# Tensor-engine warm-up matmuls, earlier start of the first Gram product, and a reordered last-tile tail with a merged final output copy

A Trainium2 kernel in raw Bass, reviewed for correctness before it was run.

## The reference

~~~python
import numpy as np
import jax
import jax.numpy as jnp
def _softmax(x, axis=-1):
    return jax.nn.softmax(x, axis=axis)
def _gelu(x):
    return jax.nn.gelu(x, approximate=True)
def _silu(x):
    return jax.nn.silu(x)
def _sigmoid(x):
    return jax.nn.sigmoid(x)
def _layernorm(x, axis=-1, eps=1e-05):
    m = jnp.mean(x, axis=axis, keepdims=True)
    v = jnp.var(x, axis=axis, keepdims=True)
    return (x - m) / jnp.sqrt(v + eps)
def _scatter_add(tgt, idx, src, axis=0):
    return tgt.at[idx].add(src)
def _segment_sum(src, seg, n):
    return jax.ops.segment_sum(src, seg, n)
kernel_name = 'mk_dlrm_tower_d1_rec_r8_8aba16'
def setup_inputs(seed: int=0):
    np.random.seed(seed)
    _w = jnp.asarray
    def _rec_inputs():
        import jax
        import jax.numpy as jnp
        _tk = jax.random.key(seed)
        ids = jnp.stack([jax.random.randint(jax.random.fold_in(_tk, 200 + f), (512,), 0, v, jnp.int32) for f, v in enumerate([125000, 12500, 1250, 1000, 1000, 12500, 1250, 12500, 1250, 12500, 1250, 1000, 1000, 12500, 1250, 12500, 1000, 1000, 1250, 1000, 1000, 1250, 12500, 1000, 12500, 1000])], axis=1)
        tbl_0 = 0.05 * jax.random.normal(jax.random.fold_in(_tk, 500 + 0), (125000, 128), jnp.float32)
        tbl_1 = 0.05 * jax.random.normal(jax.random.fold_in(_tk, 500 + 1), (12500, 128), jnp.float32)
        tbl_2 = 0.05 * jax.random.normal(jax.random.fold_in(_tk, 500 + 2), (1250, 128), jnp.float32)
        tbl_3 = 0.05 * jax.random.normal(jax.random.fold_in(_tk, 500 + 3), (1000, 128), jnp.float32)
        tbl_4 = 0.05 * jax.random.normal(jax.random.fold_in(_tk, 500 + 4), (1000, 128), jnp.float32)
        tbl_5 = 0.05 * jax.random.normal(jax.random.fold_in(_tk, 500 + 5), (12500, 128), jnp.float32)
        tbl_6 = 0.05 * jax.random.normal(jax.random.fold_in(_tk, 500 + 6), (1250, 128), jnp.float32)
        tbl_7 = 0.05 * jax.random.normal(jax.random.fold_in(_tk, 500 + 7), (12500, 128), jnp.float32)
        tbl_8 = 0.05 * jax.random.normal(jax.random.fold_in(_tk, 500 + 8), (1250, 128), jnp.float32)
        tbl_9 = 0.05 * jax.random.normal(jax.random.fold_in(_tk, 500 + 9), (12500, 128), jnp.float32)
        tbl_10 = 0.05 * jax.random.normal(jax.random.fold_in(_tk, 500 + 10), (1250, 128), jnp.float32)
        tbl_11 = 0.05 * jax.random.normal(jax.random.fold_in(_tk, 500 + 11), (1000, 128), jnp.float32)
        tbl_12 = 0.05 * jax.random.normal(jax.random.fold_in(_tk, 500 + 12), (1000, 128), jnp.float32)
        tbl_13 = 0.05 * jax.random.normal(jax.random.fold_in(_tk, 500 + 13), (12500, 128), jnp.float32)
        tbl_14 = 0.05 * jax.random.normal(jax.random.fold_in(_tk, 500 + 14), (1250, 128), jnp.float32)
        tbl_15 = 0.05 * jax.random.normal(jax.random.fold_in(_tk, 500 + 15), (12500, 128), jnp.float32)
        tbl_16 = 0.05 * jax.random.normal(jax.random.fold_in(_tk, 500 + 16), (1000, 128), jnp.float32)
        tbl_17 = 0.05 * jax.random.normal(jax.random.fold_in(_tk, 500 + 17), (1000, 128), jnp.float32)
        tbl_18 = 0.05 * jax.random.normal(jax.random.fold_in(_tk, 500 + 18), (1250, 128), jnp.float32)
        tbl_19 = 0.05 * jax.random.normal(jax.random.fold_in(_tk, 500 + 19), (1000, 128), jnp.float32)
        tbl_20 = 0.05 * jax.random.normal(jax.random.fold_in(_tk, 500 + 20), (1000, 128), jnp.float32)
        tbl_21 = 0.05 * jax.random.normal(jax.random.fold_in(_tk, 500 + 21), (1250, 128), jnp.float32)
        tbl_22 = 0.05 * jax.random.normal(jax.random.fold_in(_tk, 500 + 22), (12500, 128), jnp.float32)
        tbl_23 = 0.05 * jax.random.normal(jax.random.fold_in(_tk, 500 + 23), (1000, 128), jnp.float32)
        tbl_24 = 0.05 * jax.random.normal(jax.random.fold_in(_tk, 500 + 24), (12500, 128), jnp.float32)
        tbl_25 = 0.05 * jax.random.normal(jax.random.fold_in(_tk, 500 + 25), (1000, 128), jnp.float32)
        _rk = jax.random.fold_in(_tk, 7)
        r_dense_features = -0.000520686 + 1.00062 * jax.random.normal(jax.random.fold_in(_rk, 101), (512, 128), jnp.float32)
        W_top1 = 0.0405887 * jax.random.normal(jax.random.fold_in(_tk, 801), (607, 512), jnp.float32)
        W_top2 = 0.0441942 * jax.random.normal(jax.random.fold_in(_tk, 802), (512, 256), jnp.float32)
        W_top3 = 0.0625 * jax.random.normal(jax.random.fold_in(_tk, 803), (256, 1), jnp.float32)
        b_top1 = jnp.zeros((512,), jnp.float32)
        b_top2 = jnp.zeros((256,), jnp.float32)
        return (r_dense_features, ids, tbl_0, tbl_1, tbl_2, tbl_3, tbl_4, tbl_5, tbl_6, tbl_7, tbl_8, tbl_9, tbl_10, tbl_11, tbl_12, tbl_13, tbl_14, tbl_15, tbl_16, tbl_17, tbl_18, tbl_19, tbl_20, tbl_21, tbl_22, tbl_23, tbl_24, tbl_25, W_top1, b_top1, W_top2, b_top2, W_top3)
    r_dense_features, ids, tbl_0, tbl_1, tbl_2, tbl_3, tbl_4, tbl_5, tbl_6, tbl_7, tbl_8, tbl_9, tbl_10, tbl_11, tbl_12, tbl_13, tbl_14, tbl_15, tbl_16, tbl_17, tbl_18, tbl_19, tbl_20, tbl_21, tbl_22, tbl_23, tbl_24, tbl_25, W_top1, b_top1, W_top2, b_top2, W_top3 = _rec_inputs()
    def _L0_rec_setup():
        import jax, jax.numpy as jnp
        import numpy as np
        F = 26
        B, D = (2048, 128)
        _IU0, _IU1 = np.triu_indices(F + 1, k=1)
        _IU0 = jnp.asarray(_IU0)
        _IU1 = jnp.asarray(_IU1)
        key = jax.random.key(seed)
        k1, k2 = jax.random.split(key)
        dense_features = jax.random.normal(k1, (B, D), dtype=jnp.float32)
        sparse_features = jax.random.normal(k2, (B, F, D), dtype=jnp.float32)
        return {'dense_features': dense_features, 'sparse_features': sparse_features}
    _L0_rec_all = _L0_rec_setup()
    _L0_rec_in = {k: v for k, v in _L0_rec_all.items() if k in ()}
    del _L0_rec_all
    return {'r_dense_features': r_dense_features, 'ids': ids, 'tbl_0': tbl_0, 'tbl_1': tbl_1, 'tbl_2': tbl_2, 'tbl_3': tbl_3, 'tbl_4': tbl_4, 'tbl_5': tbl_5, 'tbl_6': tbl_6, 'tbl_7': tbl_7, 'tbl_8': tbl_8, 'tbl_9': tbl_9, 'tbl_10': tbl_10, 'tbl_11': tbl_11, 'tbl_12': tbl_12, 'tbl_13': tbl_13, 'tbl_14': tbl_14, 'tbl_15': tbl_15, 'tbl_16': tbl_16, 'tbl_17': tbl_17, 'tbl_18': tbl_18, 'tbl_19': tbl_19, 'tbl_20': tbl_20, 'tbl_21': tbl_21, 'tbl_22': tbl_22, 'tbl_23': tbl_23, 'tbl_24': tbl_24, 'tbl_25': tbl_25, 'W_top1': W_top1, 'b_top1': b_top1, 'W_top2': W_top2, 'b_top2': b_top2, 'W_top3': W_top3}
def reference(r_dense_features, ids, tbl_0, tbl_1, tbl_2, tbl_3, tbl_4, tbl_5, tbl_6, tbl_7, tbl_8, tbl_9, tbl_10, tbl_11, tbl_12, tbl_13, tbl_14, tbl_15, tbl_16, tbl_17, tbl_18, tbl_19, tbl_20, tbl_21, tbl_22, tbl_23, tbl_24, tbl_25, W_top1, b_top1, W_top2, b_top2, W_top3):
    import jax
    import jax.numpy as jnp
    def _L0_rec_ref(dense_features, sparse_features):
        import jax, jax.numpy as jnp
        import numpy as np
        F = 26
        B, D = (2048, 128)
        _IU0, _IU1 = np.triu_indices(F + 1, k=1)
        _IU0 = jnp.asarray(_IU0)
        _IU1 = jnp.asarray(_IU1)
        combined = jnp.concatenate([dense_features[:, None, :], sparse_features], axis=1)
        interactions = jnp.einsum('bfd,bgd->bfg', combined, combined)
        interactions_flat = interactions[:, _IU0, _IU1]
        return jnp.concatenate([dense_features, interactions_flat], axis=1)
    e = jnp.stack([tbl_0[ids[:, 0]], tbl_1[ids[:, 1]], tbl_2[ids[:, 2]], tbl_3[ids[:, 3]], tbl_4[ids[:, 4]], tbl_5[ids[:, 5]], tbl_6[ids[:, 6]], tbl_7[ids[:, 7]], tbl_8[ids[:, 8]], tbl_9[ids[:, 9]], tbl_10[ids[:, 10]], tbl_11[ids[:, 11]], tbl_12[ids[:, 12]], tbl_13[ids[:, 13]], tbl_14[ids[:, 14]], tbl_15[ids[:, 15]], tbl_16[ids[:, 16]], tbl_17[ids[:, 17]], tbl_18[ids[:, 18]], tbl_19[ids[:, 19]], tbl_20[ids[:, 20]], tbl_21[ids[:, 21]], tbl_22[ids[:, 22]], tbl_23[ids[:, 23]], tbl_24[ids[:, 24]], tbl_25[ids[:, 25]]], axis=1)
    z = _L0_rec_ref(r_dense_features, e)
    z = z.reshape(z.shape[0], -1)
    h = jnp.concatenate([z, r_dense_features], axis=1)
    h = jnp.maximum(h @ W_top1 + b_top1, 0.0)
    h = jnp.maximum(h @ W_top2 + b_top2, 0.0)
    y = h @ W_top3
    return y
_drawn_inputs = setup_inputs
def setup_inputs(seed=0):
    import zlib
    import numpy as np
    out = dict(_drawn_inputs(seed))
    spreads = {'b_top1': (0.0, 0.1), 'b_top2': (0.0, 0.1)}
    factors = {}
    for name, (base, spread) in spreads.items():
        noise = np.random.default_rng([zlib.crc32(name.encode()), seed]).standard_normal(out[name].shape)
        drawn = base * np.exp(spread * noise) if base else spread * noise
        out[name] = jnp.asarray(drawn.astype(out[name].dtype))
    for name, factor in factors.items():
        out[name] = (out[name] * factor).astype(out[name].dtype)
    return out
~~~

## The kernel before

This version passed the check below.

~~~python
from contextlib import ExitStack
import concourse.bass as bass
from concourse import mybir
from concourse.alu_op_type import AluOpType as ALU
F32 = mybir.dt.float32
F32R = mybir.dt.float32r
I32 = mybir.dt.int32
ACT = mybir.ActivationFunctionType
P = 128
QUAD = 32
RING = 3
EXTRA_TURNS = 2
ACT_TILES = 1
class Plan:
    EARLY = 8
    LATE = ((2, 0), (2, 1))
    ROWS = 1000
    def __init__(self, table_rows, tiles):
        small = [f for f, rows in enumerate(table_rows) if rows == self.ROWS]
        self.by_product = small[:self.EARLY + len(self.LATE)]
        self.first = [0] * self.EARLY + [first for first, _ in self.LATE]
        assert len(self.by_product) == len(self.first)
        assert [p for _, p in self.LATE] == sorted(p for _, p in self.LATE)
        always = [f for f in range(len(table_rows)) if f not in self.by_product]
        n_by_first = sorted(range(len(self.first)), key=lambda n: -self.first[n])
        tables = always + [self.by_product[n] for n in n_by_first]
        self.slots = [0] + [1 + f for f in tables]
        self.slot = [1 + tables.index(f) for f in self.by_product]
        self.gathered = [tables[:len(always) + sum(first > t for first in self.first)] for t in range(tiles)]
        self.n = len(self.slots)
        self.steps = (self.n - 1) // 2
        assert self.n % 2 == 1
        self.per_block = next(f for f in range(self.n, 0, -1) if self.n % f == 0 and f * self.steps <= P)
        self.blocks = self.n // self.per_block
    def pair_row(self, f, g):
        a, b = sorted((self.slots[f], self.slots[g]))
        return P + a * self.n - a * (a + 1) // 2 + (b - a - 1)
def build_tower(nc, plan, dense_t, gather_ids, product_ids, tables, w_pairs, W_top1, W_top2,
                b1_cols, b2_cols, w3_cols, out):
    D, B = dense_t.shape
    N1, N2 = W_top2.shape
    NT = B // P
    NE, NP = plan.EARLY, len(plan.by_product)
    NG = [len(tables_of_tile) for tables_of_tile in plan.gathered]
    row_at = [sum(NG[:t]) for t in range(NT + 1)]
    NV = plan.n
    K, FB, NBLK = plan.steps, plan.per_block, plan.blocks
    PB = FB * K
    KR = next(k for k in range(P, 0, -1) if plan.ROWS % k == 0)
    KT = plan.ROWS // KR
    KV = KT - ACT_TILES
    PER_BANK = 512 // P
    NB = [-(-n // PER_BANK) for n in NG]
    C1, C2 = N1 // P, N2 // P
    HALF = QUAD // 2
    assert ACT_TILES >= 1 and D == P and NV <= QUAD and KT * KR == plan.ROWS and HALF * NV <= 512 and C1 == 4
    turns = [[("turn", t, k) for k in range(NB[t])] for t in range(NT)]
    early = []
    ahead = [item for tile in turns for item in tile][:NB[0] + EXTRA_TURNS]
    for n in range(NE):
        early.append(("lookup", n))
        if n >= 1 and ahead:
            early.append(ahead.pop(0))
    early += ahead
    late = [[NE + x for x, (_, phase) in enumerate(plan.LATE) if phase == t] for t in range(NT)]
    def steps(t):
        left = [item for item in turns[t + 1] if item not in early] if t + 1 < NT else []
        made = [("lookup", n) for n in late[t]]
        return left[:2], [("pairs", t)] + left[2:3], made + left[3:]
    order = list(early)
    for t in range(NT):
        for part in steps(t):
            order += part
    banks = [m % 4 if m < len(early) else m % 2 for m in range(len(order))]
    emptied = [max([x for x in range(m) if banks[x] == banks[m]], default=-1) + 1 for m in range(len(order))]
    def looked_up(n):
        return order.index(("lookup", n)) + 1
    def vectors(t):
        needed = [("turn", t, NB[t] - 1)] + [("lookup", n) for n in range(NP) if plan.first[n] <= t]
        return max([order.index(item) + 1 for item in needed] + [len(early)])
    def paired(t):
        return order.index(("pairs", t)) + 1
    with ExitStack() as ctx:
        def sb(name, shape, dt=F32):
            return ctx.enter_context(nc.sbuf_tensor(name, shape, dt))
        def ps(name, shape):
            return ctx.enter_context(nc.psum_tensor(name, shape, F32))
        def sem(name):
            return ctx.enter_context(nc.semaphore(name))
        ids_g = sb("ids_g", [P, row_at[NT]], I32)
        ids_p = sb("ids_p", [KR, RING, B], I32)
        raw = sb("raw", [KR, RING, KT * D])
        high = sb("high", [KR, RING, KT * D], F32R)
        low = sb("low", [KR, RING, KT * D], F32R)
        onehot = sb("onehot", [KR, 2 * KT, B], F32R)
        row_int = sb("row_int", [P, KT], I32)
        row_no = sb("row_no", [P, KT])
        minus_row_no = sb("minus_row_no", [P, KT])
        distance = sb("distance", [KR, B])
        ident = sb("ident", [P, P])
        rows = sb("rows", [P, row_at[NT], D])
        dense = sb("dense", [D, B])
        vecs = sb("vecs", [D, B, NV])
        grid = sb("grid", [P, 2, NV + K, QUAD])
        packed = sb("packed", [P, 2, NBLK * PB])
        pairs = sb("pairs", [PB, 2, NBLK, P])
        wp = sb("wp", [PB, NBLK, N1])
        wd_ab = sb("wd_ab", [D, 2, N1])
        w2 = sb("w2", [P, C1, N2])
        w3 = sb("w3", [P, C2])
        b1 = sb("b1", [P, C1])
        b2 = sb("b2", [P, C2])
        h1 = sb("h1", [P, 2, C1, P])
        h2 = sb("h2", [P, 2, C2, P])
        y = sb("y", [1, B])
        turned = [ps(f"turned{k}", [P, 512]) for k in range(2)]
        gram = [ps(f"gram{k}", [P, 2, 512]) for k in range(2)]
        topA = ps("topA", [P, 512])
        topB = ps("topB", [P, 512])
        bank = [(turned + [topA, topB])[k] for k in banks]
        ids_g_in = sem("ids_g_in")
        table_in = [sem(f"table_in{n}") for n in range(NP)]
        dense_in = sem("dense_in")
        wp_in = sem("wp_in")
        wd_in = sem("wd_in")
        small_in = sem("small_in")
        rows_in = [[sem(f"rows_in{t}_{k}") for k in range(NB[t])] for t in range(NT)]
        out_done = sem("out_done")
        ident_zeroed = sem("ident_zeroed")
        gram_zeroed = sem("gram_zeroed")
        ident_ready = sem("ident_ready")
        iota_done = sem("iota_done")
        row_no_ready = sem("row_no_ready")
        high_ready = sem("high_ready")
        low_ready = sem("low_ready")
        onehot_dve = sem("onehot_dve")
        onehot_act = sem("onehot_act")
        distance_ready = sem("distance_ready")
        hot_used = sem("hot_used")
        bank_full = sem("bank_full")
        bank_copied = sem("bank_copied")
        dense_ready = sem("dense_ready")
        gram_ready = sem("gram_ready")
        grid_turned = sem("grid_turned")
        grid_ready = sem("grid_ready")
        packed_ready = sem("packed_ready")
        l1a = sem("l1a")
        l1b = sem("l1b")
        h1a_ready = sem("h1a_ready")
        h1b_ready = sem("h1b_ready")
        l2_done = sem("l2_done")
        h2_ready = sem("h2_ready")
        l3_done = sem("l3_done")
        y_ready = sem("y_ready")
        block = ctx.enter_context(nc.Block())
        @block.sync
        def _(sp):
            def table(n):
                if n >= RING:
                    sp.wait_ge(low_ready, n - RING + 1)
                    sp.wait_ge(onehot_dve, (n - RING + 1) * KV)
                    sp.wait_ge(onehot_act, (n - RING + 1) * ACT_TILES)
                sp.dma_start(raw[:, n % RING, :], tables[plan.by_product[n]].rearrange(
                    "(p k) d -> p (k d)", k=KT)).then_inc(table_in[n], 16)
                sp.dma_start(ids_p[:, n % RING, :], product_ids[n:n + 1, :].to_broadcast([KR, B])).then_inc(table_in[n], 16)
            def load_weights():
                sp.dma_start(wp[:, :, :], w_pairs).then_inc(wp_in, 16)
                sp.dma_start(w2[:, :, :], W_top2.rearrange("(c p) n -> p c n", p=P)).then_inc(small_in, 16)
                sp.dma_start(w3[:, :], w3_cols).then_inc(small_in, 16)
                sp.dma_start(b1[:, :], b1_cols).then_inc(small_in, 16)
                sp.dma_start(b2[:, :], b2_cols).then_inc(small_in, 16)
            sp.dma_start(ids_g[:, :], gather_ids).then_inc(ids_g_in, 16)
            for n in range(NE):
                table(n)
            sp.dma_start(dense[:, :], dense_t).then_inc(dense_in, 16)
            sp.dma_start(wd_ab[:, 0, :], W_top1[0:D, :]).then_inc(wd_in, 16)
            sp.dma_start(wd_ab[:, 1, :], W_top1[W_top1.shape[0] - D:, :]).then_inc(wd_in, 16)
            load_weights()
            for n in range(NE, NP):
                table(n)
            sp.wait_ge(y_ready, NT)
            sp.dma_start(out, y[:, :]).then_inc(out_done, 16)
            sp.wait_ge(out_done, 16)
        @block.gpsimd
        def _(pool):
            pool.iota(row_int[:, :], pattern=[[1, KT]], base=0, channel_multiplier=KT).then_inc(iota_done, 1)
            pool.memset(ident[:, :], 0.0).then_inc(ident_zeroed, 1)
            pool.wait_ge(ident_zeroed, 1)
            pool.affine_select(out=ident[:, :], in_=ident[:, :], compare_op=ALU.not_equal, fill=1.0, base=0,
                               pattern=[[-1, P]], channel_multiplier=1).then_inc(ident_ready, 1)
            pool.wait_ge(ids_g_in, 16)
            for t in range(NT):
                for s, f in enumerate(plan.gathered[t]):
                    at = row_at[t] + s
                    pool.indirect_dma_start(
                        rows[:, at, :], None, tables[f],
                        bass.IndirectOffsetOnAxis(ap=ids_g[:, at:at + 1], axis=0),
                    ).then_inc(rows_in[t][s // PER_BANK], 16)
        @block.scalar
        def _(act):
            def split_high(n):
                act.wait_ge(table_in[n], 32)
                if n >= RING:
                    act.wait_ge(bank_full, looked_up(n - RING))
                act.activation(high[:, n % RING, :], raw[:, n % RING, :], ACT.Copy).then_inc(high_ready, 1)
            def compare(n):
                first = P * plan.first[n]
                if n >= 2:
                    act.wait_ge(bank_full, looked_up(n - 2))
                for x in range(ACT_TILES):
                    made = n * ACT_TILES + x
                    k = KV + x
                    if made:
                        act.wait_ge(onehot_act, made)
                    act.activation(distance[:, first:B], ids_p[:, n % RING, first:B], ACT.Abs,
                                   bias=minus_row_no[0:KR, k:k + 1]).then_inc(distance_ready, 1)
                    act.wait_ge(distance_ready, made + 1)
                    act.activation(onehot[:, (n % 2) * KT + k, first:B], distance[:, first:B], ACT.Relu,
                                   bias=1.0, scale=-1.0).then_inc(onehot_act, 1)
            copied = [0]
            def copy_bank(item):
                m = copied[0]
                copied[0] += 1
                act.wait_ge(bank_full, m + 1)
                if item[0] == "lookup":
                    first = P * plan.first[item[1]]
                    dst, src = vecs[:, first:B, plan.slot[item[1]]], bank[m][:, first:B]
                elif item[0] == "pairs":
                    t = item[1]
                    if t >= 2:
                        act.wait_ge(l1b, t - 1)
                    dst = pairs[:, t % 2, :, :]
                    src = bank[m][0:PB, 0:NBLK * P].rearrange("p (k b) -> p k b", k=NBLK)
                else:
                    _, t, k = item
                    s = PER_BANK * k
                    n = min(PER_BANK, NG[t] - s)
                    dst = vecs[:, t * P:(t + 1) * P, 1 + s:1 + s + n].rearrange("d b s -> d s b")
                    src = bank[m][:, 0:n * P].rearrange("d (s b) -> d s b", s=n)
                act.activation(dst, src, ACT.Copy).then_inc(bank_copied, 1)
            def relu1(t):
                if t == 0:
                    act.wait_ge(small_in, 64)
                act.wait_ge(l1a, t + 1)
                if t >= 2:
                    act.wait_ge(l2_done, t - 1)
                for c in (0, 1):
                    act.activation(h1[:, t % 2, c, :], topA[:, c * P:(c + 1) * P], ACT.Relu,
                                   bias=b1[:, c:c + 1]).then_inc(h1a_ready, 1)
            def relu2(t):
                act.wait_ge(l2_done, t + 1)
                if t >= 2:
                    act.wait_ge(l3_done, t - 1)
                for c in range(C2):
                    act.activation(h2[:, t % 2, c, :], topA[:, 256 + c * P:256 + (c + 1) * P], ACT.Relu,
                                   bias=b2[:, c:c + 1]).then_inc(h2_ready, 1)
            split_high(0)
            act.wait_ge(row_no_ready, 2)
            compare(0)
            split_high(1)
            compare(1)
            for item in early:
                copy_bank(item)
                if item[0] == "lookup" and item[1] + 2 < NE:
                    split_high(item[1] + 2)
                    compare(item[1] + 2)
            for n in late[0]:
                split_high(n)
                compare(n)
            for t in range(NT):
                before_pairs, before_layer1, after = steps(t)
                for item in before_pairs + before_layer1:
                    copy_bank(item)
                relu1(t)
                for n in late[t + 1] if t + 1 < NT else []:
                    split_high(n)
                    compare(n)
                for item in after:
                    copy_bank(item)
                relu2(t)
        @block.vector
        def _(dve):
            for k in range(2):
                dve.memset(gram[k][:, :, :], 0.0).then_inc(gram_zeroed, 1)
            dve.wait_ge(iota_done, 1)
            dve.tensor_copy(row_no[:, :], row_int[:, :]).then_inc(row_no_ready, 1)
            dve.wait_ge(row_no_ready, 1)
            dve.tensor_scalar(minus_row_no[:, :], row_no[:, :], -1.0, None, ALU.mult).then_inc(row_no_ready, 1)
            def compare(n, k):
                if n >= 2:
                    dve.wait_ge(hot_used, (n - 2) * KV + k + 1)
                first = P * plan.first[n]
                dve.tensor_scalar(onehot[:, (n % 2) * KT + k, first:B], ids_p[:, n % RING, first:B], row_no[0:KR, k:k + 1], None,
                                  ALU.is_equal).then_inc(onehot_dve, 1)
            def prepare(n):
                dve.wait_ge(table_in[n], 32)
                compare(n, 0)
                dve.wait_ge(high_ready, n + 1)
                if n >= RING:
                    dve.wait_ge(bank_full, looked_up(n - RING))
                dve.tensor_tensor(low[:, n % RING, :], raw[:, n % RING, :], high[:, n % RING, :].bitcast(F32),
                                  ALU.subtract).then_inc(low_ready, 1)
                for k in range(1, KV):
                    compare(n, k)
            for n in range(NE):
                prepare(n)
            dve.wait_ge(dense_in, 16)
            dve.tensor_copy(vecs[:, :, 0], dense[:, :]).then_inc(dense_ready, 1)
            dve.wait_ge(wd_in, 32)
            dve.tensor_tensor(wd_ab[:, 0, :], wd_ab[:, 0, :], wd_ab[:, 1, :], ALU.add).then_inc(dense_ready, 1)
            def make_grid(t):
                dve.wait_ge(gram_ready, t + 1)
                if t >= 2:
                    dve.wait_ge(bank_full, paired(t - 2))
                src = gram[t % 2][:, :, 0:HALF * NV].rearrange("f k (c g) -> f g k c", g=NV)
                dve.transpose(grid[:, t % 2, 0:NV, :].rearrange("b g (k c) -> b g k c", k=2), src)\
                   .then_inc(grid_turned, 1)
                dve.wait_ge(grid_turned, t + 1)
                dve.tensor_copy(grid[:, t % 2, NV:NV + K, NV - K:NV],
                                grid[:, t % 2, 0:K, NV - K:NV]).then_inc(grid_ready, 1)
                dve.wait_ge(grid_ready, t + 1)
                one = grid[:, t % 2, 1, 0:1]
                diagonals = bass.AP(tensor=one.tensor, offset=one.offset,
                                    ap=[list(one.ap[0]), [QUAD + 1, NV], [QUAD, K]])
                dve.tensor_copy(packed[:, t % 2, :].rearrange("b (f k) -> b f k", k=K), diagonals)\
                   .then_inc(packed_ready, 1)
            def relu1(t):
                if t == 0:
                    dve.wait_ge(small_in, 64)
                dve.wait_ge(l1b, t + 1)
                if t >= 2:
                    dve.wait_ge(l2_done, t - 1)
                for c in (2, 3):
                    dve.tensor_scalar(h1[:, t % 2, c, :], topB[:, (c - 2) * P:(c - 1) * P], b1[:, c:c + 1], 0.0,
                                      ALU.add, ALU.max).then_inc(h1b_ready, 1)
            def copy_y(t):
                dve.wait_ge(l3_done, t + 1)
                dve.tensor_copy(y[0:1, t * P:(t + 1) * P], topB[0:1, 256:256 + P]).then_inc(y_ready, 1)
            for n in late[0]:
                prepare(n)
            for t in range(NT):
                if t >= 1:
                    copy_y(t - 1)
                make_grid(t)
                relu1(t)
                for n in late[t + 1] if t + 1 < NT else []:
                    prepare(n)
            copy_y(NT - 1)
        @block.tensor
        def _(pe):
            filled = [0]
            def fill_bank(item):
                m = filled[0]
                filled[0] += 1
                if emptied[m]:
                    pe.wait_ge(bank_copied, emptied[m])
                dst = bank[m]
                if item[0] == "lookup":
                    n = item[1]
                    cols = slice(P * plan.first[n], B)
                    for k in range(KT):
                        if k < KV:
                            pe.wait_ge(onehot_dve, n * KV + k + 1)
                        else:
                            pe.wait_ge(onehot_act, n * ACT_TILES + k - KV + 1)
                        if k == 0:
                            pe.wait_ge(high_ready, n + 1)
                        hot = onehot[:, (n % 2) * KT + k, cols]
                        pe.matmul(dst[:, cols], high[:, n % RING, k * D:(k + 1) * D], hot, start=(k == 0), stop=False)
                        if k == 0:
                            pe.wait_ge(low_ready, n + 1)
                        last = pe.matmul(dst[:, cols], low[:, n % RING, k * D:(k + 1) * D], hot, start=False,
                                         stop=(k == KT - 1))
                        if k < KV:
                            last.then_inc(hot_used, 1)
                elif item[0] == "pairs":
                    t = item[1]
                    pe.wait_ge(packed_ready, t + 1)
                    for k in range(NBLK):
                        last = pe.transpose(dst[0:PB, k * P:(k + 1) * P], packed[:, t % 2, k * PB:(k + 1) * PB],
                                            ident[:, :])
                else:
                    _, t, k = item
                    s, n = PER_BANK * k, min(PER_BANK, NG[t] - PER_BANK * k)
                    pe.wait_ge(rows_in[t][k], 16 * n)
                    for x in range(n):
                        last = pe.transpose(dst[:, x * P:(x + 1) * P], rows[:, row_at[t] + s + x, :], ident[:, :])
                last.then_inc(bank_full, 1)
            def make_gram(t):
                pe.wait_ge(bank_copied, vectors(t))
                if t == 0:
                    pe.wait_ge(dense_ready, 2)
                    pe.wait_ge(gram_zeroed, 2)
                if t >= 2:
                    pe.wait_ge(grid_turned, t - 1)
                for c in range(QUAD):
                    if c == HALF and t >= 1:
                        layer3(t - 1)
                    for i in range(4):
                        b = t * P + QUAD * i + c
                        col = (c % HALF) * NV
                        last = pe.matmul(gram[t % 2][QUAD * i:QUAD * i + NV, c // HALF, col:col + NV],
                                         vecs[:, b, 0:NV], vecs[:, b, 0:NV], start=True, stop=True)
                last.then_inc(gram_ready, 1)
            def chunk(c):
                return (topA, topB)[c // 2][:, (c % 2) * P:(c % 2 + 1) * P]
            def layer1_dense(t):
                if t >= 1:
                    pe.wait_ge(h2_ready, C2 * t)
                    pe.wait_ge(y_ready, t)
                for c in range(C1):
                    pe.matmul(chunk(c), wd_ab[:, 0, c * P:(c + 1) * P], dense[:, t * P:(t + 1) * P],
                              start=(c % 2 == 0), stop=False, skip_group_check=True)
            def layer1_pairs(t):
                if t == 0:
                    pe.wait_ge(wp_in, 16)
                pe.wait_ge(bank_copied, paired(t))
                for c in range(C1):
                    for k in range(NBLK):
                        last = pe.matmul(chunk(c), wp[:, k, c * P:(c + 1) * P], pairs[:, t % 2, k, :], start=False,
                                         stop=(k == NBLK - 1), skip_group_check=True)
                    if c == 1:
                        last.then_inc(l1a, 1)
                last.then_inc(l1b, 1)
            def layer2(t):
                pe.wait_ge(h1a_ready, 2 * (t + 1))
                for c in range(C1):
                    if c == 2:
                        pe.wait_ge(h1b_ready, 2 * (t + 1))
                    for c2 in range(C2):
                        last = pe.matmul(topA[:, 256 + c2 * P:256 + (c2 + 1) * P], w2[:, c, c2 * P:(c2 + 1) * P],
                                         h1[:, t % 2, c, :], start=(c == 0 and c2 == 0), stop=(c == C1 - 1),
                                         skip_group_check=True)
                last.then_inc(l2_done, 1)
            def layer3(t):
                pe.wait_ge(h2_ready, C2 * (t + 1))
                for c in range(C2):
                    last = pe.matmul(topB[0:1, 256:256 + P], w3[:, c:c + 1], h2[:, t % 2, c, :], start=(c == 0),
                                     stop=(c == C2 - 1))
                last.then_inc(l3_done, 1)
            pe.wait_ge(ident_ready, 1)
            for item in early:
                fill_bank(item)
            for t in range(NT):
                make_gram(t)
                if t == 0:
                    pe.wait_ge(small_in, 64)
                layer1_dense(t)
                before_pairs, before_layer1, after = steps(t)
                for item in before_pairs + before_layer1:
                    fill_bank(item)
                layer1_pairs(t)
                for item in after:
                    fill_bank(item)
                layer2(t)
            layer3(NT - 1)
def kernel(**inputs):
    import numpy as np
    import concourse.bacc as bacc
    from concourse.bass_utils import run_bass_kernel_spmd
    dense = np.asarray(inputs["r_dense_features"])
    ids = np.asarray(inputs["ids"])
    B, F = ids.shape
    tables = [np.ascontiguousarray(inputs[f"tbl_{f}"]) for f in range(F)]
    plan = Plan([t.shape[0] for t in tables], B // P)
    W_top1 = np.ascontiguousarray(inputs["W_top1"])
    C1, C2 = inputs["b_top1"].shape[0] // P, inputs["b_top2"].shape[0] // P
    order = [[plan.pair_row(f, (f + k) % plan.n) for f in range(plan.per_block * blk, plan.per_block * (blk + 1))
              for k in range(1, plan.steps + 1)] for blk in range(plan.blocks)]
    w_pairs = np.ascontiguousarray(np.stack([W_top1[rows] for rows in order], axis=1))
    by_tile = ids.reshape(B // P, P, F)
    arrays = {
        "dense_t": np.ascontiguousarray(dense.T),
        "gather_ids": np.concatenate([by_tile[t][:, plan.gathered[t]] for t in range(B // P)], axis=1),
        "product_ids": np.ascontiguousarray(ids.T[plan.by_product]),
        "w_pairs": w_pairs,
        "W_top1": W_top1,
        "W_top2": np.ascontiguousarray(inputs["W_top2"]),
        "b1_cols": np.ascontiguousarray(np.asarray(inputs["b_top1"]).reshape(C1, P).T),
        "b2_cols": np.ascontiguousarray(np.asarray(inputs["b_top2"]).reshape(C2, P).T),
        "w3_cols": np.ascontiguousarray(np.asarray(inputs["W_top3"]).reshape(C2, P).T),
    }
    arrays |= {f"tbl_{f}": t for f, t in enumerate(tables)}
    nc = bacc.Bacc("TRN2", target_bir_lowering=False, num_devices=1)
    ap = {n: nc.dram_tensor(n, a.shape, mybir.dt.from_np(a.dtype), kind="ExternalInput").ap()
          for n, a in arrays.items()}
    y = nc.dram_tensor("y_out", (B, 1), F32, kind="ExternalOutput").ap()
    build_tower(nc, plan, ap["dense_t"], ap["gather_ids"], ap["product_ids"],
                [ap[f"tbl_{f}"] for f in range(F)], ap["w_pairs"], ap["W_top1"], ap["W_top2"],
                ap["b1_cols"], ap["b2_cols"], ap["w3_cols"], y.rearrange("b o -> o b"))
    r = run_bass_kernel_spmd(nc, [arrays], core_ids=[0])
    return r.results[0]["y_out"]
~~~

## The change

The change aims to shorten the kernel at both ends. At the start, sixteen throwaway identity matmuls keep the tensor engine busy so its clock is up before the real work, and the first Gram product waits only for the vectors it reads. At the end, layer 2 of the next-to-last tile is delayed behind the last Gram product, and the last two tiles run layer 3 back to back into neighbouring columns of `topB`, so one copy evacuates both. One more transpose batch also moves ahead of each tile's pair transposes.

~~~diff
--- before.py
+++ after.py
@@ -8,8 +8,9 @@
 ACT = mybir.ActivationFunctionType
 P = 128
 QUAD = 32
 RING = 3
+WARM_UP = 16
 EXTRA_TURNS = 2
 ACT_TILES = 1
 class Plan:
     EARLY = 8
@@ -53,8 +54,9 @@
     NB = [-(-n // PER_BANK) for n in NG]
     C1, C2 = N1 // P, N2 // P
     HALF = QUAD // 2
     assert ACT_TILES >= 1 and D == P and NV <= QUAD and KT * KR == plan.ROWS and HALF * NV <= 512 and C1 == 4
+    assert NT % 2 == 0 and NT >= 4
     turns = [[("turn", t, k) for k in range(NB[t])] for t in range(NT)]
     early = []
     ahead = [item for tile in turns for item in tile][:NB[0] + EXTRA_TURNS]
     for n in range(NE):
@@ -65,9 +67,9 @@
     late = [[NE + x for x, (_, phase) in enumerate(plan.LATE) if phase == t] for t in range(NT)]
     def steps(t):
         left = [item for item in turns[t + 1] if item not in early] if t + 1 < NT else []
         made = [("lookup", n) for n in late[t]]
-        return left[:2], [("pairs", t)] + left[2:3], made + left[3:]
+        return left[:3], [("pairs", t)] + left[3:4], made + left[4:]
     order = list(early)
     for t in range(NT):
         for part in steps(t):
             order += part
@@ -76,9 +78,9 @@
     def looked_up(n):
         return order.index(("lookup", n)) + 1
     def vectors(t):
         needed = [("turn", t, NB[t] - 1)] + [("lookup", n) for n in range(NP) if plan.first[n] <= t]
-        return max([order.index(item) + 1 for item in needed] + [len(early)])
+        return max(order.index(item) for item in needed) + 1
     def paired(t):
         return order.index(("pairs", t)) + 1
     with ExitStack() as ctx:
         def sb(name, shape, dt=F32):
@@ -177,9 +179,9 @@
             sp.dma_start(wd_ab[:, 1, :], W_top1[W_top1.shape[0] - D:, :]).then_inc(wd_in, 16)
             load_weights()
             for n in range(NE, NP):
                 table(n)
-            sp.wait_ge(y_ready, NT)
+            sp.wait_ge(y_ready, NT - 1)
             sp.dma_start(out, y[:, :]).then_inc(out_done, 16)
             sp.wait_ge(out_done, 16)
         @block.gpsimd
         def _(pool):
@@ -268,17 +270,20 @@
                 split_high(n)
                 compare(n)
             for t in range(NT):
                 before_pairs, before_layer1, after = steps(t)
+                if t == NT - 1:
+                    relu2(t - 1)
                 for item in before_pairs + before_layer1:
                     copy_bank(item)
                 relu1(t)
                 for n in late[t + 1] if t + 1 < NT else []:
                     split_high(n)
                     compare(n)
                 for item in after:
                     copy_bank(item)
-                relu2(t)
+                if t != NT - 2:
+                    relu2(t)
         @block.vector
         def _(dve):
             for k in range(2):
                 dve.memset(gram[k][:, :, :], 0.0).then_inc(gram_zeroed, 1)
@@ -332,21 +337,22 @@
                     dve.wait_ge(l2_done, t - 1)
                 for c in (2, 3):
                     dve.tensor_scalar(h1[:, t % 2, c, :], topB[:, (c - 2) * P:(c - 1) * P], b1[:, c:c + 1], 0.0,
                                       ALU.add, ALU.max).then_inc(h1b_ready, 1)
-            def copy_y(t):
-                dve.wait_ge(l3_done, t + 1)
-                dve.tensor_copy(y[0:1, t * P:(t + 1) * P], topB[0:1, 256:256 + P]).then_inc(y_ready, 1)
+            def copy_y(t, n):
+                dve.wait_ge(l3_done, t + n)
+                at = 256 + P * (t % 2)
+                dve.tensor_copy(y[0:1, t * P:(t + n) * P], topB[0:1, at:at + n * P]).then_inc(y_ready, 1)
             for n in late[0]:
                 prepare(n)
             for t in range(NT):
-                if t >= 1:
-                    copy_y(t - 1)
+                if 1 <= t < NT - 1:
+                    copy_y(t - 1, 1)
                 make_grid(t)
                 relu1(t)
                 for n in late[t + 1] if t + 1 < NT else []:
                     prepare(n)
-            copy_y(NT - 1)
+            copy_y(NT - 2, 2)
         @block.tensor
         def _(pe):
             filled = [0]
             def fill_bank(item):
@@ -388,14 +394,14 @@
                 last.then_inc(bank_full, 1)
             def make_gram(t):
                 pe.wait_ge(bank_copied, vectors(t))
                 if t == 0:
-                    pe.wait_ge(dense_ready, 2)
+                    pe.wait_ge(dense_ready, 1)
                     pe.wait_ge(gram_zeroed, 2)
                 if t >= 2:
                     pe.wait_ge(grid_turned, t - 1)
                 for c in range(QUAD):
-                    if c == HALF and t >= 1:
+                    if c == HALF and 1 <= t < NT - 1:
                         layer3(t - 1)
                     for i in range(4):
                         b = t * P + QUAD * i + c
                         col = (c % HALF) * NV
@@ -404,11 +410,17 @@
                 last.then_inc(gram_ready, 1)
             def chunk(c):
                 return (topA, topB)[c // 2][:, (c % 2) * P:(c % 2 + 1) * P]
             def layer1_dense(t):
-                if t >= 1:
+                if t == 0:
+                    pe.wait_ge(bank_copied, len(early))
+                    pe.wait_ge(dense_ready, 2)
+                else:
                     pe.wait_ge(h2_ready, C2 * t)
-                    pe.wait_ge(y_ready, t)
+                    if t < NT - 1:
+                        pe.wait_ge(y_ready, t)
+                    else:
+                        pe.wait_ge(y_ready, NT - 2)
                 for c in range(C1):
                     pe.matmul(chunk(c), wd_ab[:, 0, c * P:(c + 1) * P], dense[:, t * P:(t + 1) * P],
                               start=(c % 2 == 0), stop=False, skip_group_check=True)
             def layer1_pairs(t):
@@ -434,26 +446,35 @@
                 last.then_inc(l2_done, 1)
             def layer3(t):
                 pe.wait_ge(h2_ready, C2 * (t + 1))
                 for c in range(C2):
-                    last = pe.matmul(topB[0:1, 256:256 + P], w3[:, c:c + 1], h2[:, t % 2, c, :], start=(c == 0),
+                    last = pe.matmul(topB[0:1, 256 + P * (t % 2):256 + P * (t % 2 + 1)], w3[:, c:c + 1], h2[:, t % 2, c, :], start=(c == 0),
                                      stop=(c == C2 - 1))
                 last.then_inc(l3_done, 1)
             pe.wait_ge(ident_ready, 1)
+            for _ in range(WARM_UP):
+                pe.matmul(gram[0][:, 0, 0:P], ident[:, :], ident[:, :], start=True, stop=True)
             for item in early:
                 fill_bank(item)
             for t in range(NT):
                 make_gram(t)
                 if t == 0:
                     pe.wait_ge(small_in, 64)
-                layer1_dense(t)
                 before_pairs, before_layer1, after = steps(t)
-                for item in before_pairs + before_layer1:
-                    fill_bank(item)
+                if t < NT - 1:
+                    layer1_dense(t)
+                    for item in before_pairs + before_layer1:
+                        fill_bank(item)
+                else:
+                    layer2(t - 1)
+                    fill_bank(("pairs", t))
+                    layer1_dense(t)
                 layer1_pairs(t)
                 for item in after:
                     fill_bank(item)
-                layer2(t)
+                if t != NT - 2:
+                    layer2(t)
+            layer3(NT - 2)
             layer3(NT - 1)
 def kernel(**inputs):
     import numpy as np
     import concourse.bacc as bacc
~~~

## The check

The check is the build for the chip, then a run in the instruction-level simulator with its race detector on. The run must end, and the outputs must be finite and agree with the reference within bounds. The ways it can end:

A. it passes
B. a data race: two accesses to the same memory (SBUF, PSUM or DRAM) that nothing orders, a PSUM bank conflict among them
C. a semaphore race: a wait that different increments can meet, or an increment or clear that is not ordered with a wait and can change what the wait sees
D. deadlock or hang: instructions wait on each other for ever, whether the build finds the cycle, the simulator stops, or the run times out
E. NaN or inf turns up in an output or on the way
F. wrong values: finite, but they differ from the reference by more than the check allows
G. a read of memory that was never written or still holds another tile's data, or an access out of bounds
H. the build refuses the kernel: no space, an operand or instruction that the hardware rules do not allow, or a check of the builder such as low-precision accumulation
I. the chip stops the program with an error

## The review, before the run

Sizes: NT=4, NG=[18,18,16,16], NB=[5,5,4,4], NV=27, NP=10. `early` has 15 items and `order` has 32.

**PSUM `gram[0]` at start-up (least trust).** The new loop `pe.matmul(gram[0][:, 0, 0:P], ident[:, :], ident[:, :], start=True, stop=True)` runs right after `pe.wait_ge(ident_ready, 1)`.
- `ident_ready` comes from Pool's iota, memset and `affine_select` chain. Pool waits there only for its own `ident_zeroed`.
- The vector engine opens with `dve.memset(gram[k][:, :, :], 0.0).then_inc(gram_zeroed, 1)`, and for k=0 this covers the same columns on all 128 partitions.
- The only PE wait on that semaphore is `pe.wait_ge(gram_zeroed, 2)` in `make_gram(0)`, after the warm-up and all fifteen early fills.
- DVE waits for nothing from PE before the memset, so neither direction is ordered. Two engines write the same bytes of one bank.
- The Trainium skill's PSUM page says a TensorE write meeting a VectorE write on one bank and quadrant is a collision that hardware does not arbitrate.
- The final numbers would probably survive. The real Gram products overwrite rows 0–26 of each quadrant, and `diagonals` reads only columns f<27. That does not order the writes.

**Earlier Gram product.** `vectors(0)` falls from 15 to 14, because lookup 7 is item 13 and turn (0,4) is item 10. Item 14 writes `vecs` only for tile 1, which `make_gram(0)` does not read. `dense_ready >= 1` covers `vecs[:, :, 0]`. The dropped guards reappear in `layer1_dense(0)` as `bank_copied >= 15` and `dense_ready >= 2`, before `topA`, `topB` and `wd_ab` are used. Safe. The others are `vectors(1)`=18, `vectors(2)`=26 and `vectors(3)`=31, each covering its last turn and lookups.

**Bank ring.** With `left[:3]`, items 15 to 18 use banks 1, 0, 1, 0 with `emptied` 14, 13, 16, 17. PE and ACT walk the same list. For t=3 the only item is `pairs`, so `fill_bank(("pairs", t))` matches ACT's copy. Safe.

**Last-tile order.** ACT starts t=3 with `relu2(2)`, which needs `l2_done >= 3`. PE supplies it after `make_gram(3)`, which needs only `bank_copied >= 31` and `grid_turned >= 2`. ACT and DVE have produced both by then. `layer1_dense(3)` needs `h2_ready >= 6` from `relu2(2)` and `y_ready >= 2`. `pairs` 3, `relu1(3)`, `layer2(3)`, `relu2(3)` and the two `layer3` calls then follow. No cycle.

**`topA` and `topB` reuse.** `layer2(2)` writes `topA` after `h1a_ready >= 6`, when ACT has read layer 1. `layer1_dense(3)` waits for `relu2(2)` to read `topA`. Both final `layer3` calls follow `layer2(3)`, which waited for `h1b_ready >= 8`, so DVE has finished with `topB`. `layer3(3)`'s start flag clears bits, not `layer3(2)`'s data. Safe.

**`h1` and `h2` parity.** `relu1(3)` waits for `l2_done >= 2`, and `relu2(3)` waits for `l3_done >= 2`. Tile 2's values sit in the other half. Safe.

**Output counts.** `copy_y(0,1)`, `copy_y(1,1)` and `copy_y(2,2)` wait for `l3_done` 1, 2 and 4. They read columns 256, 384 and 256:512, matching `layer3`'s parity offset. `y_ready` totals 3, and SP waits for NT-1=3. All 512 outputs are written.

**Initialisation, dtypes, build.** `ident` is complete before the warm-up. The warm-up output is 128 fp32 columns, inside one bank, and each matmul is a closed group. Nothing suggests a build refusal.

Chances: A 6%, B 89%, C 1%, D 1%, E 0.5%, F 1%, G 0.5%, H 0.5%, I 0.5%.

Forecast: B

## The result

The version failed with a data race.

~~~text
PsumBankConflict: PSUM bank conflict (core 0): PE WRITE(gram0) and the earlier DVE WRITE(gram0) both use PSUM bank 2, partitions 0-31, and nothing orders them: the earlier instruction is DVE instruction #1 and engine PE is only synchronized with DVE instructions through #0. Two engines may not access one 2048-byte PSUM bank within the same 32-partition quadrant at the same time, reads included and whether or not their bytes overlap (here partitions 0-127 on DVE and 0-127 on PE): the bank is one single-ported RAM per partition and the hardware does not arbitrate. On trn2 the NEFF runs to completion and NRT reports TRAINIUM_NC_ERROR_TYPE_PSUM_COLLISION (NRT_EXEC_COMPLETED_WITH_ERR, code 1004), a colliding read can return corrupted data and a colliding Activation or DVE write is mostly dropped; measured for every pairing of a PE write, an Activation read or write and a DVE read or write in one block, clean across quadrants and across banks. Order the two with a semaphore wait, or put them on different banks. (neuron-cc's scheduler fences such pairs, in a pass concourse does not run; Tile serializes the accesses to each PSUM bank.)
Prior Instruction I-492 : DVE Memset out=[dt.float32@gram0_set:[[1024, 128], [1, 1024]]] mode=Const constant=0  update:S[gram_zeroed]++1
Current Instruction I-715 :  PE Matmult wait:S[ident_ready]>=1 out=[dt.float32@gram0_set:[[1024, 128], [1, 128]]] in=[dt.float32@ident_set:[[128, 128], [1, 128]], dt.float32@ident_set:[[128, 128], [1, 128]]] start_tensor_calc=True stop_tensor_calc=True tile_size=(128, 128) tile_position=(0, 0) 
~~~

## The repair

A later version passed the same check. Against the failing version:

~~~diff
--- before.py
+++ after.py
@@ -452,7 +452,7 @@
                 last.then_inc(l3_done, 1)
             pe.wait_ge(ident_ready, 1)
             for _ in range(WARM_UP):
-                pe.matmul(gram[0][:, 0, 0:P], ident[:, :], ident[:, :], start=True, stop=True)
+                pe.matmul(topB[:, 0:P], ident[:, :], ident[:, :], start=True, stop=True)
             for item in early:
                 fill_bank(item)
             for t in range(NT):
~~~

## Why

**The fault.** The change adds two lines to the tensor engine's program, directly after `pe.wait_ge(ident_ready, 1)`:

`for _ in range(WARM_UP):`
`    pe.matmul(gram[0][:, 0, 0:P], ident[:, :], ident[:, :], start=True, stop=True)`

The vector engine's program opens with `dve.memset(gram[k][:, :, :], 0.0).then_inc(gram_zeroed, 1)` for k = 0 and 1. For k = 0 this writes all 1024 columns of `gram[0]` on 128 partitions. The warm-up writes columns 0 to 127 of the same tensor on the same partitions.

Nothing orders these two writes.
- PE has waited only on `ident_ready`. Pool raises it after its own iota, memset and `affine_select`, and waits on nothing from DVE along the way.
- The wait that belongs to the memsets, `pe.wait_ge(gram_zeroed, 2)`, sits in `make_gram(0)`, after the warm-up and all the early fills.
- The first PE wait on anything DVE made is `pe.wait_ge(onehot_dve, n * KV + k + 1)` in the first lookup, also after the warm-up.
- DVE waits on nothing before its memset, so the reverse order is not enforced either.

In the version before the change, PE first touched `gram` inside `make_gram(0)`, behind the `gram_zeroed` wait. The wait was in the right place until a new first user appeared ahead of it.

**The message.** The earlier access is the memset, `gram0_set:[[1024, 128], [1, 1024]]`, named as DVE instruction #1. The later one is a matmul with output `[[1024, 128], [1, 128]]`, `ident` as both inputs and `wait:S[ident_ready]>=1`. That wait stands immediately before the loop, so this is the first warm-up trip. "Only synchronized with DVE instructions through #0" means that no wait so far puts PE after the memset, which is #1. The bytes overlap here, but the message says sharing the bank within one 32-partition quadrant would be enough.

**The repair.** One line changes: the warm-up now writes `topB[:, 0:P]`. This is a cure, because PE is the first engine to use `topB`.
- The early fills take banks `m % 4` from `turned + [topA, topB]`, so `topB` is first filled at m = 3, by PE.
- Item 3 of `early` is lookup 2. Its first matmul has `start=True`, and with `plan.first` equal to 0 it covers all 512 columns. It follows the warm-up in PE's own order and replaces its residue.
- ACT first reads `topB` after `act.wait_ge(bank_full, m + 1)`, that is `bank_full` at 4. PE raises that count on matmuls and transposes issued after the warm-up.
- DVE first reads `topB` in `relu1(0)`, after `l1b`, which is later still.

The repaired version passed the same check and differs from the failing one only in this line. The rest of the change therefore has nothing to do with the fault: the earlier first Gram product, the moved guards in `layer1_dense`, the transpose batch moved ahead of the pair transposes, the reordered last tile and the merged output copy.

**Another way.** Moving the `gram_zeroed` wait ahead of the warm-up would also order the pair, but would hold the warm-up back until both memsets end. Not run.

**Not settled.** The printed result is the conflict alone, and no comparison of the failing version's output is shown. The code suggests correct values: the Gram products overwrite rows 0 to 26 of each quadrant, and `diagonals` selects only columns f < 27 of the transposed grid. No run shows it. Nor does any run show whether the warm-up gains time.

## On a chip

It could do harm: the Trainium skill's PSUM page reports, from measurement, that a TensorE write and a VectorE write on one bank and quadrant at the same time raise `PSUM_COLLISION`, end the run with status 1004 and mostly drop the VectorE write. Whether the memset and the warm-up would overlap in time on a given run is not shown; by the code, the memset's zeros are not needed for the selected results, so the error status is the surer harm.

## The review in hindsight

The review was right on both the cause and the letter. The deciding step was to ask what stands behind the one semaphore PE had waited on: "`ident_ready` comes from Pool's iota, memset and `affine_select` chain. Pool waits there only for its own `ident_zeroed`." That ruled out any indirect ordering with DVE. It then placed the only `gram_zeroed` wait after the warm-up, and checked the reverse direction with "DVE waits for nothing from PE before the memset".

It also kept apart the question of values from the question of order: "The final numbers would probably survive" was followed by "That does not order the writes." The areas it marked safe are consistent with the repair, which changes none of their lines, though it adds an earlier write to `topB`, and passes.

## What to carry to other kernels

When a change adds an earlier write to a buffer, list every other engine's accesses that share bytes with it, or in PSUM a bank and 32-partition quadrant, and check that a wait orders each of them with the new write; an existing wait further down the same program does not hold the new write back. Scratch work whose result nobody reads still counts as an access, and in PSUM the unit to check is the bank and 32-partition quadrant rather than the bytes. A bank that PE is the first to use and later overwrites in full, with matmuls of the same row tile, is a candidate for scratch matmuls; check there too that every other engine's access waits for something that completes after the scratch work.
